# A change to a kernel

A Trainium2 kernel in raw Bass. Each change is traced through the code before it is run; then its result is given, and at the end why.

## The inputs

From the reference program:

~~~python
kernel_name = 'mk_seq_postln_d1_jaxref_r4_b56138'
_drawn_inputs = setup_inputs
def setup_inputs(seed: int=0):
    np.random.seed(seed)
    _w = jnp.asarray
    def _L0_attn_setup():
        import jax, jax.numpy as jnp
        import numpy as np
        import math
        D_MODEL = 512
        NUM_HEADS = 16
        HEAD_DIM = D_MODEL // NUM_HEADS
        key = jax.random.key(seed)
        k_x, k_wqkv, k_bqkv, k_wo, k_bo = jax.random.split(key, 5)
        B, S = (2, 512)
        scale = 1.0 / math.sqrt(D_MODEL)
        return {'x': jax.random.normal(k_x, (B, S, D_MODEL), dtype=jnp.float32), 'w_qkv': jax.random.normal(k_wqkv, (3 * D_MODEL, D_MODEL), dtype=jnp.float32) * scale, 'b_qkv': jax.random.normal(k_bqkv, (3 * D_MODEL,), dtype=jnp.float32) * 0.01, 'w_out': jax.random.normal(k_wo, (D_MODEL, D_MODEL), dtype=jnp.float32) * scale, 'b_out': jax.random.normal(k_bo, (D_MODEL,), dtype=jnp.float32) * 0.01}
    _L0_attn_in = _L0_attn_setup()
    def _L0_ffn_setup():
        import jax, jax.numpy as jnp
        import numpy as np
        ZERO_POINT = 128.0
        def _dequant(wq, scale):
            return (wq.astype(jnp.float32) - ZERO_POINT) * scale[:, None]
        key = jax.random.key(seed)
        ks = jax.random.split(key, 7)
        H, I = (512, 2048)
        B, S = (2, 512)
        hidden_state = jax.random.normal(ks[0], (B, S, H), dtype=jnp.float32)
        gate_w = jax.random.randint(ks[1], (I, H), 0, 64, dtype=jnp.int32)
        up_w = jax.random.randint(ks[2], (I, H), 0, 64, dtype=jnp.int32)
        down_w = jax.random.randint(ks[3], (H, I), 0, 64, dtype=jnp.int32)
        gate_scale = jax.random.uniform(ks[4], (I,), dtype=jnp.float32) * 0.02
        up_scale = jax.random.uniform(ks[5], (I,), dtype=jnp.float32) * 0.02
        down_scale = jax.random.uniform(ks[6], (H,), dtype=jnp.float32) * 0.02
        return {'hidden_state': hidden_state, 'gate_w': gate_w, 'gate_scale': gate_scale, 'up_w': up_w, 'up_scale': up_scale, 'down_w': down_w, 'down_scale': down_scale}
    _L0_ffn_in = _L0_ffn_setup()
    _d = {'L0_attn_x': _L0_attn_in['x'], 'L0_attn_w_qkv': _L0_attn_in['w_qkv'], 'L0_attn_b_qkv': _L0_attn_in['b_qkv'], 'L0_attn_w_out': _L0_attn_in['w_out'], 'L0_attn_b_out': _L0_attn_in['b_out'], 'L0_ffn_gate_w': _L0_ffn_in['gate_w'], 'L0_ffn_gate_scale': _L0_ffn_in['gate_scale'], 'L0_ffn_up_w': _L0_ffn_in['up_w'], 'L0_ffn_up_scale': _L0_ffn_in['up_scale'], 'L0_ffn_down_w': _L0_ffn_in['down_w'], 'L0_ffn_down_scale': _L0_ffn_in['down_scale']}
    _x0 = _d['L0_attn_x']
    _d['L0_attn_x'] = jax.random.normal(jax.random.fold_in(jax.random.key(seed), 1), (4, 512, 512), dtype=_x0.dtype)
    del _x0
    return _d
def setup_inputs(seed=0):
    import zlib
    import numpy as np
    out = dict(_drawn_inputs(seed))
    spreads = {}
    factors = {}
    for name, (base, spread) in spreads.items():
        noise = np.random.default_rng([zlib.crc32(name.encode()), seed]).standard_normal(out[name].shape)
        drawn = base * np.exp(spread * noise) if base else spread * noise
        out[name] = jnp.asarray(drawn.astype(out[name].dtype))
    for name, factor in factors.items():
        out[name] = (out[name] * factor).astype(out[name].dtype)
    return out
~~~

## The kernel

This version passes the check below. Parts that the changes do not touch are left out, as marked.

~~~python
import concourse.bass as bass
from concourse import mybir
from contextlib import ExitStack
from itertools import chain
def postln_block_kernel(nc: bass.Bass, x, w_qkv, b_qkv, w_out, b_out, gate_w, gate_scale, up_w, up_scale,
                        down_w, down_scale, out):
    F32, F32R, I32, U32 = mybir.dt.float32, mybir.dt.float32r, mybir.dt.int32, mybir.dt.uint32
    BF16 = mybir.dt.bfloat16
    ALU, ACT = mybir.AluOpType, mybir.ActivationFunctionType
    P = 128
    B, S, D = x.shape
    HD = 32
    H = D // HD
    I = gate_w.shape[0]
    ND = D // P
    NT = S // P
    NI = I // P
    HG = P // HD
    NG = H // HG
    NE = 3 * D
    QH = NT // 2
    GROUPS = B * NG
    SCALE = float(HD) ** -0.5
    EPS = 1e-5
    ZERO_POINT = 128.0
    EXACT = 257
    FLOOR = -3.0e38
    TPR = 4
    STEPS = 16
    SCORE_STEPS = {0: (0, (2,)), 3: (0, (3,)), 8: (1, (0, 1))}
    PER_GROUP = len(SCORE_STEPS)
    MAX_STEPS = {0: (0, 2, (0, 1, 2, 3)), 3: (0, 3, (0, 1)), 4: (0, 3, (2, 3)),
                 8: (1, 0, (0, 1, 2, 3)), 9: (1, 1, (0, 1)), 10: (1, 1, (2, 3))}
    EXP_STEPS = {1: (0, 2, (0, 1)), 2: (0, 2, (2, 3)), 4: (0, 3, (0, 1)), 5: (0, 3, (2, 3)),
                 9: (1, 0, (0, 1)), 10: (1, 0, (2, 3)), 11: (1, 1, (0, 1)), 13: (1, 1, (2, 3))}
    def tasks_of(hf):
        pairs = [(hf, kb, heads, (QH * hf, QH * hf + 1)) for kb in range(QH * hf + 1) for heads in ((0, 1), (2, 3))]
        return pairs + [(hf, QH * hf + 1, tuple(range(HG)), (QH * hf + 1,))]
    TASKS = tasks_of(0) + tasks_of(1)
    BLOCKS = len(TASKS)
    TASK_STEPS = [0, 0, 2, 8, 8, 10, 10, 12, 12, 15]
    PRODUCTS = [(0, 1), (2,), (3, 4), (5, 6), (7, 8), (9,)]
    PRODUCT_STEPS = [8, 8, 12, 12, STEPS, STEPS]
    INVERSE_STEP = 15
    SLOTS = 6
    X_STEPS = [4, 4, 6, 6]
    W_TILES = [(kind, n) for n in range(2) for kind in "qk"] + [("v", t) for t in range(NT)] + [
        (kind, n) for n in range(2, NG) for kind in "qk"] + [("o", n) for n in range(ND)]
    NW = len(W_TILES)
    W_STEPS = {(0, 4): 8, (0, 7): 9, (1, 2): 12, (1, 4): 10, (1, 7): 11, (1, 9): 13, (1, 13): 14, (2, 2): 15}
    W_ORDER = list(range(8)) + [W_STEPS[at] for at in sorted(W_STEPS)]
    def w_tile(kind, n):
        return W_TILES.index((kind, n))
    def w_row(i):
        kind, n = W_TILES[i]
        return "qkvo".index(kind) * D + n * P
    MM = 3 * ND
    LAST = B - 1
    EVEN = [8, 0, 0, 4, 0, 4, 8, 0, 6, 0, 6, 0, 6, 0, 0, 6]
# ... lines 60 to 72 left out
        before = [("o", b - 1, t) for t in range(QH, NT)] if b > 0 else []
# ... lines 74 to 80 left out
    def tasks_at(s):
        return [i for i in range(BLOCKS) if TASK_STEPS[i] == s]
    def products_at(s):
        return [m for m in range(len(PRODUCTS)) if PRODUCT_STEPS[m] == s]
    def x_at(G, s):
        return [t for t in range(NT) if X_STEPS[t] == s] if G % NG == 2 else []
    FILLING = [filling(G) for G in range(GROUPS)]
    ENDED = {}
# ... lines 89 to 92 left out
    WORK = 3
    PLACE = {}
    class Banks:
        def __init__(self):
            self.uses, self.ended, self.busy, self.now = [0] * WORK, list(range(-WORK, 0)), {}, 0
        def start(self, job):
            free = [i for i in range(WORK) if i not in self.busy.values()]
            i = min(free, key=lambda n: self.ended[n])
            PLACE[job] = (i, self.uses[i])
            self.uses[i] += 1
            self.busy[job] = i
        def end(self, job):
            self.now += 1
            self.ended[self.busy.pop(job)] = self.now
        def whole(self, *jobs):
            for job in jobs:
                self.start(job)
                self.end(job)
        def part(self, jobs, done, count):
            for n in range(done, done + count):
                if n % MM == 0:
                    self.start(jobs[n // MM])
                if n % MM == MM - 1:
                    self.end(jobs[n // MM])
# ... lines 117 to 135 left out
    y1_dram = nc.dram_tensor("y1_scratch", (B * S, D), F32, kind="Internal").ap()
    gate_short = nc.dram_tensor("gate_short", (I, D), BF16, kind="Internal").ap()
    up_short = nc.dram_tensor("up_short", (I, D), BF16, kind="Internal").ap()
    down_short = nc.dram_tensor("down_short", (D, I), BF16, kind="Internal").ap()
# ... lines 140 to 145 left out
    gate_v = gate_w.rearrange("(i p) d -> i p d", p=P)
    up_v = up_w.rearrange("(i p) d -> i p d", p=P)
    down_v = down_w.rearrange("(t p) (r c) -> r t p c", p=P, c=TPR * P)
    FIRST_PIECES = [("g", 0), ("u", 0), ("g", 1), ("u", 1)] + [("d", 0, t) for t in range(ND)]
    def pieces_at(i):
        r, t = i // TPR + 1, i % TPR
        return ([("g", i + 2), ("u", i + 2)] if i + 2 < NI else []) + [("d", r, t) if r < NI // TPR else ("y", t)]
    PIECES = FIRST_PIECES + [p for i in range(NI) for p in pieces_at(i)]
    WEIGHTS = [p for p in PIECES if p[0] != "y"]
    INTS = 2
    HIDS = NT
    SHIFTS = 2
    CHUNKS = NI // TPR
    TURNS = list(range(9)) + [("y", 0)] + list(range(9, 12)) + [("y", 2)] + list(range(12, NI))
    LOADS = len(scan_v) * B
    PER_SCAN = 2
    SCAN_FIRST = 2
    SCAN_AT = [(SCAN_FIRST, 10), (SCAN_FIRST, 14)] + [(SCAN_FIRST + n, s) for n in range(1, LOADS) for s in (6, 14)]
    def of_batch(view, b):
        return view[bass.ds(b, 1)].rearrange("o p t d -> (o p) t d")
    ctx = ExitStack()
    with ctx:
        def sb(name, shape, dt=F32, where=ctx):
            return where.enter_context(nc.sbuf_tensor(name, shape, dt))
        def sem(name):
            return ctx.enter_context(nc.semaphore(name))
# ... lines 172 to 184 left out
        minus_zero = sb("minus_zero", [P, 1])
# ... lines 186 to 212 left out
        P_WIDTH = [(qb + 1) * P for qb in range(NT)]
# ... lines 214 to 227 left out
        w_int = sb("w_int", [P, INTS, D], I32, ffn)
# ... lines 229 to 231 left out
        SPARE = D - 2 * NI
# ... lines 233 to 238 left out
        w_shift = sb("w_shift", [P, SHIFTS, D], F32, ffn)
# ... lines 240 to 246 left out
        exact_weights, wide_weights = (gateT, upT, downT), (gateT_wide, upT_wide, downT_wide)
        bank = [ctx.enter_context(nc.psum_tensor(f"bank{i}", [P, 512], F32)) for i in range(8)]
# ... lines 249 to 266 left out
        score_full = [sem(f"score_full{j}") for j in range(HG)]
# ... lines 268 to 287 left out
        fw_loaded = [sem(f"fw_loaded{i}") for i in range(INTS)]
        fw_shifted = sem("fw_shifted")
        short_ready = [sem(f"short_ready{r}") for r in range(CHUNKS)]
        staged = [[sem(f"staged_{kind}{r}") for r in range(CHUNKS)] for kind in "gud"]
        piece_full = sem("piece_full")
        fw_placed = sem("fw_placed")
# ... lines 294 to 314 left out
        def wait_alone(eng, sem, value):
            value = eng.to_reg(value) if not isinstance(value, int) else value
            eng.wait_ge(consts_ready, 1)
            eng.wait_ge(sem, value)
        def turns_of(ahead):
            return TURNS if ahead else list(range(NI))
        def piece_place(piece, weights):
            gateT, upT, downT = weights
            kind, n = piece[:2]
            if kind == "g":
                return gateT[:, :, n * P:(n + 1) * P]
            if kind == "u":
                return upT[:, :, n * P:(n + 1) * P]
            if kind == "d":
                return downT[:, TPR * n:TPR * (n + 1), piece[2] * P:(piece[2] + 1) * P]
            return yT_next[:, n, :].rearrange("p (t q) -> p t q", t=NT)
        def full_by(n, weights):
            return n + 1 if weights is wide_weights else sum(piece[0] == "y" for piece in PIECES[:n + 1])
        def piece_evicted(piece):
            if piece[0] == "y":
                return yT_kept, piece[1] + 1
            return fw_placed, WEIGHTS.index(piece) + 1
        def wait_full(eng, *job):
            i, n = PLACE[job]
            eng.wait_ge(work_full[i], n + 1)
        def wait_drained(eng, *job):
            i, n = PLACE[job]
            eng.wait_ge(work_drained[i], n + 1)
        def bank_of(*job):
            return work[PLACE[job][0]]
        def drained_of(*job):
            return work_drained[PLACE[job][0]]
        def evict_task(eng, G, i, copy):
            wait_full(eng, "t", G, i)
            copy(probsT[:, (G * BLOCKS + i) % SLOTS, :], bank_of("t", G, i)[:, :]).then_inc(drained_of("t", G, i), 1)
        def residual(b):
            return scan_buf if b == LAST else z_tok
        block = ctx.enter_context(nc.Block())
        @block.sync
        def _(sp):
            def load_w(i):
                kind, n = W_TILES[i]
                src = w_out[n * P:(n + 1) * P, :] if kind == "o" else w_qkv[w_row(i):w_row(i) + P, :]
                sp.dma_start(w_stage[:, i, :], src).then_inc(w_loaded[i], 16)
            def load_x(t):
                sp.dma_start(x_tok[:, t, :], x_v[0][:, t, :]).then_inc(x_first[t], 16)
# ... lines 361 to 375 left out
            def load_x_ahead(b):
                for t in range(NT):
                    wait_full(sp, "x", b - 1, t)
                if b < B:
                    sp.dma_start(x_tok[:, :, :], x_v[b]).then_inc(x_loaded, 16)
                else:
                    sp.wait_ge(y1_stored, 16 * NT)
                    sp.dma_start(x_tok[:, :, :], y1_v[0]).then_inc(x_loaded, 16)
            load_x_ahead(1)
            def store_y1(b):
                for t in range(NT):
                    sp.wait_ge(y1_done, b * NT + t + 1)
                    sp.dma_start(y1_v[b][:, t, :], z_tok[:, t, :]).then_inc(y1_stored, 16)
            def load_scan(n):
                if n == 0:
                    wait_full(sp, "w", NW - 1)
                else:
                    sp.wait_ge(scanned, n * PER_SCAN)
                sp.dma_start(scan_buf[:, :, :].bitcast(I32),
                             scan_v[n % len(scan_v)][n // len(scan_v)]).then_inc(scan_loaded, 16)
            def load_piece(m):
                kind, n = WEIGHTS[m][:2]
                if m >= INTS:
                    sp.wait_ge(fw_shifted, m - INTS + 1)
                src = gate_v[n] if kind == "g" else up_v[n] if kind == "u" else down_v[n, WEIGHTS[m][2]]
                sp.dma_start(w_int[:, m % INTS, :], src).then_inc(fw_loaded[m % INTS], 16)
            def load_short(r):
                sp.wait_ge(short_ready[r], 48)
                rows = slice(r * TPR * P, (r + 1) * TPR * P)
                for c in range(ND):
                    cols = slice(c * P, (c + 1) * P)
                    sp.dma_start(stage[r][:, 0, c, :], gate_short[rows, cols], transpose=True).then_inc(staged[0][r], 16)
                for c in range(ND):
                    cols = slice(c * P, (c + 1) * P)
                    sp.dma_start(stage[r][:, 1, c, :], up_short[rows, cols], transpose=True).then_inc(staged[1][r], 16)
                for t in range(TPR):
                    cols = slice((r * TPR + t) * P, (r * TPR + t + 1) * P)
                    sp.dma_start(stage[r][:, 2, t, :], down_short[:, cols], transpose=True).then_inc(staged[2][r], 16)
            for G in range(GROUPS):
                b, g = divmod(G, NG)
                if SCAN_FIRST <= G < SCAN_FIRST + LOADS:
                    load_scan(G - SCAN_FIRST)
                if g == 2 and b == LAST:
                    sp.wait_ge(scanned, LOADS * PER_SCAN)
                    sp.dma_start(scan_buf[:, :, :], x_v[b]).then_inc(z_loaded, 16)
                if g == 2 and b + 2 <= B:
                    load_x_ahead(b + 2)
                if g == 3 and b > 0:
                    store_y1(b - 1)
                    if b < LAST:
                        sp.wait_ge(y1_stored, b * (16 * NT))
                        sp.dma_start(z_tok[:, :, :], x_v[b]).then_inc(z_loaded, 16)
            wait_full(sp, "o", LAST - 1, NT - 1)
            load_short(0)
            load_short(1)
            for j in range(HG):
                sp.wait_ge(score_full[j], GROUPS * PER_GROUP)
            with nc.allow_non_contiguous_dma(reason="a scale per partition"):
                sp.dma_start(g_scale[:, :], gate_scale.rearrange("(c p) -> p c", p=P)).then_inc(scales_loaded, 16)
                sp.dma_start(u_scale[:, :], up_scale.rearrange("(c p) -> p c", p=P)).then_inc(scales_loaded, 16)
            sp.dma_start(d_scale[:, :], down_scale.partition_broadcast(P)).then_inc(scales_loaded, 16)
            for t in range(NT):
                wait_full(sp, "x", B, t)
            sp.dma_start(x_tok[:, :, :], y1_v[1]).then_inc(y_loaded, 16)
            for m in range(INTS):
                load_piece(m)
            for t in range(NT):
                wait_drained(sp, "o", B - 1, t)
            load_short(2)
            for m in range(INTS, len(WEIGHTS)):
                if m == INTS + len(FIRST_PIECES) + 6:
                    for t in range(TPR):
                        sp.wait_ge(*piece_evicted(("g", t)))
                        sp.wait_ge(*piece_evicted(("u", t)))
                        sp.wait_ge(*piece_evicted(("d", 0, t)))
                    load_short(3)
                load_piece(m)
            store_y1(B - 1)
            sp.wait_ge(y1_stored, 16 * B * NT)
            sp.dma_start(z_tok[:, :, :], y1_v[0]).then_inc(r_loaded, 16)
            def store_out(b):
                for t in range(NT):
                    wait_alone(sp, out_done, b * NT + t + 1)
                    sp.dma_start(of_batch(out_v, b)[:, t, :], z_tok[:, t, :]).then_inc(out_stored, 16)
            def ffn_batch(b, ahead):
                if ahead:
                    wait_alone(sp, yT_kept, b * ND)
                    sp.dma_start(x_tok[:, :, :], of_batch(y1_v, b + 1)).then_inc(y_loaded, 16)
                store_out(b - 1)
                wait_alone(sp, out_stored, b * (16 * NT))
                sp.dma_start(z_tok[:, :, :], of_batch(y1_v, b)).then_inc(r_loaded, 16)
# ... lines 467 to 472 left out
        def _(pool):
# ... lines 474 to 476 left out
            nc.gpsimd.memset(minus_zero[:, :], -ZERO_POINT)
            nc.gpsimd.memset(half_power[:, :], -0.5).then_inc(pool_step, 1)
            pool.wait_ge(pool_step, 1)
            nc.gpsimd.affine_select(out=ident[:, :], in_=ident[:, :], compare_op=ALU.not_equal, fill=1.0, base=0,
                                    pattern=[[-1, P]], channel_multiplier=1)
            nc.gpsimd.affine_select(out=causal[:, S - P:S], in_=causal[:, S - P:S], compare_op=ALU.is_ge, fill=FLOOR,
                                    base=0, pattern=[[-1, P]], channel_multiplier=1).then_inc(consts_ready, 1)
            def root(b, var, rstd):
                pool.wait_ge(var, b + 1)
                nc.gpsimd.tensor_tensor(ln_rstd[:, :], ln_var[:, :], half_power[:, :], ALU.pow).then_inc(rstd, 1)
            def apply_norm(b, t):
                if t == 0:
                    root(b, var_done, rstd_done)
                    wait_alone(pool, rstd_done, b + 1)
                nc.gpsimd.tensor_scalar(z_tok[:, t, :], z_tok[:, t, :], ln_mv[:, t, 0:1], ln_rstd[:, t:t + 1],
                                        ALU.subtract, ALU.mult).then_inc(y1_done, 1)
            def att_lo(G):
                b, g = divmod(G, NG)
                pool.wait_ge(att_hi_done, G + 1)
                nc.gpsimd.tensor_tensor(attT_lo[b % 2][:, g, :], attT[:, :], attT_hi[b % 2][:, g, :].bitcast(F32),
                                        ALU.subtract).then_inc(att_ready, 1)
            def widen_inverse(G):
                wait_alone(pool, inv_done, 2 * (G + 1))
                nc.gpsimd.tensor_copy(inv_wide[:, :, :, :], inv_sum[:, :, :].unsqueeze(3).broadcast_to(
                    (P, NT, HG, HD))).then_inc(inv_widened, 1)
            def add_bias(b):
                pool.wait_ge(bias_o_loaded, 16)
                pool.wait_ge(z_loaded, b * 16 + 16)
                for t in range(NT):
                    last = nc.gpsimd.tensor_tensor(residual(b)[:, t, :], residual(b)[:, t, :], bias_o[:, :], ALU.add)
                last.then_inc(res_ready, 1)
            def shorten(n):
                r, kind = divmod(n, 3)
                part = slice(r * TPR * P, (r + 1) * TPR * P)
                if kind == 0:
                    nc.gpsimd.dma_start(gate_short[part, :], gate_w[part, :]).then_inc(short_ready[r], 16)
                if kind == 1:
                    nc.gpsimd.dma_start(up_short[part, :], up_w[part, :]).then_inc(short_ready[r], 16)
                if kind == 2:
                    nc.gpsimd.dma_start(down_short[:, part], down_w[:, part]).then_inc(short_ready[r], 16)
            def choose_path():
                pool.wait_ge(scan_rows_done, 1)
                nc.gpsimd.tensor_reduce(scan_top[:, :], scan_rows[:, :], mybir.AxisListType.XYZWC, ALU.max).then_inc(scan_top_done, 1)
                pool.wait_ge(scan_top_done, 1)
                nc.gpsimd.tensor_scalar(wide_flag[:, :], scan_top[:, :], 0.0, None, ALU.is_gt).then_inc(scan_done, 1)
            for G in range(GROUPS):
                b, g = divmod(G, NG)
# ... lines 524 to 530 left out
                if g == 2 and b > 0:
                    for t in range(NT):
                        apply_norm(b - 1, t)
                if g == 0 and b > 0:
                    add_bias(b - 1)
            add_bias(LAST)
            att_lo(GROUPS - 1)
            for t in range(NT):
                apply_norm(B - 1, t)
            with pool.Fori(0, B - 1) as b:
                root(b, var2_done, rstd2_done)
            for t in range(NT):
                pool.wait_ge(var2_done, B + t)
                nc.gpsimd.tensor_tensor(ln_rstd[:, t:t + 1], ln_var[:, t:t + 1], half_power[:, t:t + 1],
                                        ALU.pow).then_inc(rstd2_done, 1)
        @block.scalar
        def _(act):
            act.wait_ge(consts_ready, 1)
            nc.scalar.activation(ln_rstd[:, :], half_power[:, :], ACT.Exp).then_inc(act_warm, 1)
            def w_hi(i):
                wait_full(act, "w", i)
                nc.scalar.activation(wT_hi[:, :, w_row(i):w_row(i) + P],
                                     bank_of("w", i)[:, :].rearrange("p (c e) -> p c e", c=ND),
                                     ACT.Copy).then_inc(w_hi_done, 1)
            def x_hi(b, t):
                wait_full(act, "x", b, t)
                nc.scalar.activation(xT_hi[:, :, t * P:(t + 1) * P],
                                     bank_of("x", b, t)[:, :].rearrange("p (c q) -> p c q", c=ND),
                                     ACT.Copy).then_inc(x_hi_done, 1)
            def exponential(G, qb, j):
                act.wait_ge(max_done, (G * NT + qb) * HG + j + 1)
                nc.scalar.activation(probs[qb][:, j, :], probs[qb][:, j, :], ACT.Exp, bias=neg_max[:, qb, j:j + 1],
                                     scale=-1.0, accum_out=row_sum[:, qb, j:j + 1]).then_inc(exp_done, 1)
            def keep_inverse(G):
                wait_full(act, "r", G)
                if G > 0:
                    act.wait_ge(att_ready, G)
                nc.scalar.activation(attT[:, :], bank_of("r", G)[:, :], ACT.Copy).then_inc(drained_of("r", G), 1)
            def att_hi(G):
                b, g = divmod(G, NG)
                act.wait_ge(normed, G + 1)
                nc.scalar.activation(attT_hi[b % 2][:, g, :], attT[:, :], ACT.Copy).then_inc(att_hi_done, 1)
            def scan(n):
                act.wait_ge(scan_loaded, (n // PER_SCAN + 1) * 16)
                w = NT // PER_SCAN
                t = n % PER_SCAN * w
                rows = scan_buf[:, t:t + w, :].rearrange("p t d -> p (t d)")
                nc.scalar.activation(rows, rows.bitcast(U32), ACT.Relu, bias=minus_exact[:, 0:1],
                                     accum_out=scan_sums[:, n:n + 1]).then_inc(scanned, 1)
# ... lines 580 to 614 left out
            att_hi(GROUPS - 1)
            def widen_piece(piece):
                kind = "gud".index(piece[0])
                if kind == 2:
                    r, t = piece[1:]
                    act.wait_ge(staged[kind][r], 16 * TPR)
                    nc.scalar.activation(downT[:, r * TPR + t, :], stage[r][:, kind, t, :], ACT.Identity,
                                         bias=minus_zero[:, 0:1]).then_inc(piece_evicted(piece)[0], 1)
                else:
                    r, t = divmod(piece[1], TPR)
                    act.wait_ge(staged[kind][r], 16 * ND)
                    nc.scalar.activation(piece_place(piece, exact_weights), stage[r][:, kind, :, t * P:(t + 1) * P],
                                         ACT.Identity, bias=minus_zero[:, 0:1]).then_inc(piece_evicted(piece)[0], 1)
            def evict_piece(n, weights):
                if weights is exact_weights and PIECES[n][0] != "y":
                    widen_piece(PIECES[n])
                    return
                act.wait_ge(piece_full, full_by(n, weights))
                nc.scalar.activation(piece_place(PIECES[n], weights),
                                     piece_bank[n % 2][:, :].rearrange("p (c e) -> p c e", c=TPR),
                                     ACT.Copy).then_inc(piece_evicted(PIECES[n])[0], 1)
            def gate_out(b, i, bank):
                act.wait_ge(gate_full, b * NI + i + 1)
                nc.scalar.activation(silu[:, i % 2, :], bank[:, :], ACT.Silu,
                                     scale=g_scale[:, i:i + 1]).then_inc(silu_done, 1)
            def hidden_hi(b, i):
                act.wait_ge(hid_done, b * NI + i + 1)
                nc.scalar.activation(hid_hi[:, i % HIDS, :], hid[:, i % 2, :], ACT.Copy).then_inc(hid_hi_done, 1)
            def y_hi(b):
                act.wait_ge(up_full, (b + 1) * NI)
                for c in range(ND):
                    act.wait_ge(yT_kept, b * ND + c + 1)
                    nc.scalar.activation(xT_hi[:, c, :], yT_next[:, c, :], ACT.Copy).then_inc(yT_hi_done, 1)
            def first_batch(weights):
                for n in range(len(FIRST_PIECES)):
                    if n == 0:
                        wait_full(act, "k", GROUPS - 1)
                    if FIRST_PIECES[n] == ("d", 0, 0):
                        wait_full(act, "o", B - 1, NT - 1)
                        act.wait_ge(res_ready, B)
                    evict_piece(n, weights)
                act.wait_ge(scales_loaded, 48)
                n = len(FIRST_PIECES)
                for i in range(NI):
                    gate_out(0, i, gate_acc[0])
                    hidden_hi(0, i)
                    for m in range(len(pieces_at(i))):
                        evict_piece(n + m, weights)
                    n += len(pieces_at(i))
            act.wait_ge(scan_done, 1)
            wide = act.value_load(wide_flag[0:1, 0:1], min_val=0, max_val=1)
            with act.If(wide < 1):
                first_batch(exact_weights)
            with act.If(wide > 0):
                first_batch(wide_weights)
            y_hi(0)
            def ffn_batch(b, ahead):
                turns = turns_of(ahead)
                for n, i in enumerate(turns):
                    if isinstance(i, tuple):
                        for c in (i[1], i[1] + 1):
                            act.wait_ge(yT_full, (b - 1) * ND + c + 1)
                            nc.scalar.activation(yT_next[:, c, :], (gate_acc, up_acc)[c % 2][n % 2][:, :],
                                                 ACT.Copy).then_inc(yT_kept, 1)
                    else:
                        gate_out(b, i, gate_acc[n % 2])
                        hidden_hi(b, i)
                if ahead:
                    y_hi(b)
# ... lines 684 to 687 left out
        def _(dve):
            nc.vector.memset(ln_stat[:, :, :], 0.0)
            nc.vector.memset(ln_mv[:, :, :], 0.0).then_inc(d_done, 1)
            dve.wait_ge(consts_ready, 1)
            def w_lo(i):
                dve.wait_ge(w_hi_done, W_ORDER.index(i) + 1)
                cols = slice(w_row(i), w_row(i) + P)
                nc.vector.tensor_tensor(wT_lo[:, :, cols], bank_of("w", i)[:, :].rearrange("p (c e) -> p c e", c=ND),
                                        wT_hi[:, :, cols].bitcast(F32), ALU.subtract).then_inc(drained_of("w", i), 1)
            def x_lo(b, t):
                dve.wait_ge(x_hi_done, b * NT + t + 1)
                tok = slice(t * P, (t + 1) * P)
                nc.vector.tensor_tensor(xT_lo[:, :, tok], bank_of("x", b, t)[:, :].rearrange("p (c q) -> p c q", c=ND),
                                        xT_hi[:, :, tok].bitcast(F32), ALU.subtract).then_inc(drained_of("x", b, t), 1)
            def queries_or_keys(kind, G):
                wait_full(dve, kind, G)
                chunk = "qk".index(kind) * NG + G % NG
                nc.vector.tensor_scalar((q_sb, k_sb)["qk".index(kind)][G % 2][:, :], bank_of(kind, G)[:, :],
                                        bias_qk[:, chunk:chunk + 1], None, ALU.add).then_inc(drained_of(kind, G), 1)
            def values(b, t):
                wait_full(dve, "v", b, t)
                nc.vector.tensor_tensor(v_tok[b % 2][:, t, :], bank_of("v", b, t)[:, :], bias_v[:, :],
                                        ALU.add).then_inc(drained_of("v", b, t), 1)
            def tile_max(G, qb, j):
                w = P_WIDTH[qb]
                first = P_WIDTH[0] if qb == 1 else 0
                dve.wait_ge(score_full[j], G * PER_GROUP + max(qb - 1, 0) + 1)
                nc.vector.tensor_tensor_reduce(
                    out=probs[qb][:, j, :], in0=score[j][:, first:first + w], in1=causal[:, S - w:S], scale=-SCALE, scalar=-FLOOR,
                    op0=ALU.add, op1=ALU.min, accum_out=neg_max[:, qb, j:j + 1]).then_inc(max_done, 1)
            def inverse_sum(G, hf):
                qbs = slice(QH * hf, QH * (hf + 1))
                dve.wait_ge(exp_done, (G * NT + QH * (hf + 1)) * HG)
                nc.vector.reciprocal(inv_sum[:, qbs, :], row_sum[:, qbs, :]).then_inc(inv_done, 1)
            def normalise(G):
                wait_drained(dve, "r", G)
                dve.wait_ge(pv_full, G + 1)
                nc.vector.tensor_tensor(attT[:, :], pv_acc[:, :], attT[:, :], ALU.mult).then_inc(normed, 1)
            def statistics(b, t, stat, mv):
                nc.vector.bn_stats(ln_stat[:, t, :], z_tok[:, t, :]).then_inc(stat, 1)
                wait_alone(dve, stat, b * NT + t + 1)
                nc.vector.bn_aggr(ln_mv[:, t, :], ln_stat[:, t, :]).then_inc(mv, 1)
            def variance(b, mv, var):
                dve.wait_ge(mv, (b + 1) * NT)
                nc.vector.tensor_scalar(ln_var[:, :], ln_mv[:, :, 1], EPS, None, ALU.add).then_inc(var, 1)
            def apply_norm(b, t, rstd, done):
                dve.wait_ge(rstd, b + 1)
                nc.vector.tensor_scalar(z_tok[:, t, :], z_tok[:, t, :], ln_mv[:, t, 0:1], ln_rstd[:, t:t + 1],
                                        ALU.subtract, ALU.mult).then_inc(done, 1)
            def outputs(b, t):
                wait_full(dve, "o", b, t)
                if t == 0:
                    dve.wait_ge(res_ready, b + 1)
                    if b == LAST:
                        dve.wait_ge(y1_stored, 16 * b * NT)
                nc.vector.tensor_tensor(z_tok[:, t, :], bank_of("o", b, t)[:, :], residual(b)[:, t, :],
                                        ALU.add).then_inc(drained_of("o", b, t), 1)
            def output_statistics(b, t):
                wait_drained(dve, "o", b, t)
                statistics(b, t, stat_done, mv_done)
            def take(job):
                if job[0] in "qk":
                    queries_or_keys(*job)
                if job[0] == "v":
                    values(*job[1:])
                if job[0] == "o":
                    outputs(*job[1:])
            def shift_piece(m):
                dve.wait_ge(fw_loaded[m % INTS], 16 * (m // INTS + 1))
                if m >= SHIFTS:
                    dve.wait_ge(*piece_evicted(WEIGHTS[m - SHIFTS]))
                nc.vector.tensor_scalar(w_shift[:, m % SHIFTS, :], w_int[:, m % INTS, :], -ZERO_POINT, None,
                                        ALU.add).then_inc(fw_shifted, 1)
            x_lo(0, 0)
            w_lo(0)
            x_lo(0, 1)
            x_lo(0, 2)
            x_lo(0, 3)
            w_lo(1)
            dve.wait_ge(bias_qk_loaded, 16)
            take(("q", 0))
            take(("k", 0))
# ... lines 770 to 781 left out
            for G in range(GROUPS):
                b, g = divmod(G, NG)
                if G == GROUPS - 1:
                    dve.wait_ge(scanned, LOADS * PER_SCAN)
                    nc.vector.tensor_reduce(scan_rows[:, :], scan_sums[:, :], mybir.AxisListType.X, ALU.max).then_inc(scan_rows_done, 1)
                for s in range(STEPS):
                    for job in ENDED.get(G * STEPS + s, []):
# ... lines 789 to 815 left out
            def hidden(b, i, bank):
                dve.wait_ge(up_full, b * NI + i + 1)
                dve.wait_ge(silu_done, b * NI + i + 1)
                nc.vector.scalar_tensor_tensor(out=hid[:, i % 2, :], in0=bank[:, :], scalar=u_scale[:, i:i + 1],
                                               in1=silu[:, i % 2, :], op0=ALU.mult, op1=ALU.mult).then_inc(hid_done, 1)
                dve.wait_ge(hid_hi_done, b * NI + i + 1)
                nc.vector.tensor_tensor(hid_lo[:, i % HIDS, :], hid[:, i % 2, :], hid_hi[:, i % HIDS, :].bitcast(F32),
                                        ALU.subtract).then_inc(hid_ready, 1)
            def y_lo(b):
                for c in range(ND):
                    dve.wait_ge(yT_hi_done, b * ND + c + 1)
                    nc.vector.tensor_tensor(xT_lo[:, c, :], yT_next[:, c, :], xT_hi[:, c, :].bitcast(F32),
                                            ALU.subtract).then_inc(yT_done, 1)
            def drain_down(b, t):
                dve.wait_ge(down_full, (b + 1) * NI - (NT - 1 - t if isinstance(b, int) and b == LAST else 0))
                nc.vector.tensor_tensor(d_scaled[:, t, :], down_acc[t][:, :], d_scale[:, :], ALU.mult).then_inc(d_done, 1)
            def add_residual(b, t):
                dve.wait_ge(d_done, b * NT + t + 2)
                nc.vector.tensor_tensor(z_tok[:, t, :], d_scaled[:, t, :], z_tok[:, t, :], ALU.add).then_inc(z2_done, 1)
                dve.wait_ge(z2_done, b * NT + t + 1)
                statistics(b, t, stat2_done, mv2_done)
            def finish(b):
                dve.wait_ge(r_loaded, b * 16 + 16)
                for t in range(NT):
                    add_residual(b, t)
                    yield
                variance(b, mv2_done, var2_done)
                yield
                for t in range(NT):
                    apply_norm(b, t, rstd2_done, out_done)
                    yield
            variance(B - 1, mv_done, var_done)
            for m in range(len(FIRST_PIECES)):
                shift_piece(m)
            m = len(FIRST_PIECES)
            dve.wait_ge(scales_loaded, 48)
            for i in range(NI):
                hidden(0, i, up_acc[0])
                for piece in pieces_at(i):
                    if piece in WEIGHTS:
                        shift_piece(m)
                        m += 1
            y_lo(0)
            for t in range(NT):
                drain_down(0, t)
            def ffn_batch(b, ahead):
                steps = finish(b - 1)
                for n, i in enumerate(turns_of(ahead)):
                    if not isinstance(i, tuple):
                        hidden(b, i, up_acc[n % 2])
                        next(steps, None)
                if ahead:
                    y_lo(b)
                    for t in range(NT):
                        drain_down(b, t)
            with dve.Fori(1, B - 1) as b:
                ffn_batch(b, True)
            ffn_batch(B - 1, False)
            dve.wait_ge(r_loaded, LAST * 16 + 16)
            for t in range(NT):
                drain_down(LAST, t)
                add_residual(LAST, t)
                dve.wait_ge(mv2_done, LAST * NT + t + 1)
                nc.vector.tensor_scalar(ln_var[:, t:t + 1], ln_mv[:, t, 1:2], EPS, None, ALU.add).then_inc(var2_done, 1)
                if t > 0:
                    apply_norm(LAST + t - 1, t - 1, rstd2_done, out_done)
# ... lines 882 to 885 left out
            def bank_for(*job):
                i, n = PLACE[job]
                if n > 0:
                    pe.wait_ge(work_drained[i], n)
                return work[i]
            def full_of(*job):
                return work_full[PLACE[job][0]]
            def transpose_weights(i):
                pe.wait_ge(w_loaded[i], 16)
                acc = bank_for("w", i)
                for c in range(ND):
                    last = nc.tensor.transpose(acc[:, c * P:(c + 1) * P], w_stage[:, i, c * P:(c + 1) * P], ident[:, :])
                last.then_inc(full_of("w", i), 1)
            def transpose_x(b, t):
                if b == 0:
                    pe.wait_ge(x_first[t], 16)
                elif t == 0:
                    pe.wait_ge(x_loaded, b * 16)
                acc = bank_for("x", b, t)
                for c in range(ND):
                    last = nc.tensor.transpose(acc[:, c * P:(c + 1) * P], x_tok[:, t, c * P:(c + 1) * P], ident[:, :])
                last.then_inc(full_of("x", b, t), 1)
# ... lines 908 to 964 left out
            def products(job):
                if job[0] in "qk":
                    return project(*job)
                return project_values(*job[1:]) if job[0] == "v" else project_out(*job[1:])
# ... lines 969 to 984 left out
            def transpose_task(G, i):
                hf, kb, heads, qbs = TASKS[i]
                if i == 0 or TASKS[i - 1][0] != hf:
                    pe.wait_ge(exp_done, (G * NT + QH * hf + 1) * HG + HG // 2)
                elif i == 1 or TASKS[i - 2][0] != hf:
                    pe.wait_ge(exp_done, (G * NT + QH * hf + 2) * HG)
                acc = bank_for("t", G, i)
                blocks = [(j, qb) for j in heads for qb in qbs]
                for m, (j, qb) in enumerate(blocks):
                    last = nc.tensor.transpose(acc[:, m * P:(m + 1) * P], probs[qb][:, j, kb * P:(kb + 1) * P],
                                               ident[:, :])
                last.then_inc(full_of("t", G, i), 1)
# ... lines 997 to 1016 left out
            def transpose_inverse(G):
                acc = bank_for("r", G)
                pe.wait_ge(inv_widened, G + 1)
                for qb in range(NT):
                    last = nc.tensor.transpose(acc[:, qb * P:(qb + 1) * P],
                                               inv_wide[:, qb, :, :].rearrange("p j d -> p (j d)"), ident[:, :])
                last.then_inc(full_of("r", G), 1)
# ... lines 1024 to 1077 left out
                def transpose_y(b, c, acc):
                    if c == 0:
                        pe.wait_ge(y_loaded, b * 16)
                    for t in range(NT):
                        last = nc.tensor.transpose(acc[:, t * P:(t + 1) * P], x_tok[:, t, c * P:(c + 1) * P], ident[:, :])
                    return last
# ... lines 1084 to 1099 left out
                def gate_up(b, i, n, arrived):
                    cols = slice(i * P, (i + 1) * P)
                    for kind, w, acc, full in (("g", w_gate, gate_acc, gate_full), ("u", w_up, up_acc, up_full)):
                        if isinstance(b, int) and b == 0:
                            pe.wait_ge(*piece_evicted((kind, i)))
                        for c in range(ND):
                            if i == 0 and kind == "g":
                                arrived(c)
                            nc.tensor.matmul(acc[n][:, :], w[:, c, cols], form(xT_hi[:, c, :]), start=c == 0, stop=False)
                            last = nc.tensor.matmul(acc[n][:, :], w[:, c, cols], form(xT_lo[:, c, :]), start=False, stop=c == ND - 1)
                        last.then_inc(full, 1)
                def down_block(b, i, t):
                    tok = slice(t * P, (t + 1) * P)
                    nc.tensor.matmul(down_acc[t][:, :], form(hid_hi[:, i % HIDS, tok]), w_down[:, i, :], start=i == 0, stop=False)
                    return nc.tensor.matmul(down_acc[t][:, :], form(hid_lo[:, i % HIDS, tok]), w_down[:, i, :], start=False,
                                            stop=i == NI - 1)
                def down(b, i):
                    pe.wait_ge(hid_ready, b * NI + i + 1)
                    if i == 0:
                        pe.wait_ge(d_done, b * NT + 1)
                        if isinstance(b, int) and b == 0:
                            for t in range(NT):
                                wait_drained(pe, "o", B - 1, t)
                            pe.wait_ge(normed, GROUPS)
                    for t in range(NT):
                        last = down_block(b, i, t)
                    last.then_inc(down_full, 1)
# ... lines 1127 to 1147 left out
                def ffn_batch(b, ahead):
                    turns = turns_of(ahead)
                    for n, i in enumerate(turns):
                        if n >= 2:
                            before = turns[n - 2]
                            if isinstance(before, tuple):
                                pe.wait_ge(yT_kept, b * ND + before[1] + 2)
                            else:
                                pe.wait_ge(hid_done, b * NI + before + 1)
                        if isinstance(i, tuple):
                            for c in (i[1], i[1] + 1):
                                transpose_y(b + 1, c, (gate_acc, up_acc)[c % 2][n % 2]).then_inc(yT_full, 1)
                            continue
                        gate_up(b, i, n % 2, lambda c: pe.wait_ge(yT_done, (b - 1) * ND + c + 1))
                        if i >= 1 and (ahead or i - 1 < NI - NT):
                            down(b, i - 1)
                    if ahead:
                        down(b, NI - 1)
# ... lines 1166 to 1183 left out
_INS = ['L0_attn_x', 'L0_attn_w_qkv', 'L0_attn_b_qkv', 'L0_attn_w_out', 'L0_attn_b_out', 'L0_ffn_gate_w',
        'L0_ffn_gate_scale', 'L0_ffn_up_w', 'L0_ffn_up_scale', 'L0_ffn_down_w', 'L0_ffn_down_scale']
def kernel(**inputs):
# ... lines 1187 to 1192 left out
    for name in _INS:
        a = _np.ascontiguousarray(inputs[name])
        arrays[f"in_{name}_dram"] = a
        args.append(nc.dram_tensor(f"in_{name}_dram", a.shape, _mybir.dt.from_np(a.dtype), kind="ExternalInput").ap())
    shape = inputs['L0_attn_x'].shape
    args.append(nc.dram_tensor("out_0_dram", shape, _mybir.dt.float32, kind="ExternalOutput").ap())
# ... lines 1199 to 1202 left out
~~~

## The check

Each version is built for the chip and then run in the instruction-level simulator with its race detector on. The run must end, and the outputs must be finite and agree with the reference within bounds. A version can fail by a data race, a semaphore race, a deadlock, NaN or inf, wrong values, a read of memory that it has not written, or a refusal by the build. The simulator fills memory that was never written with NaN and refuses most reads of bytes that still belong to an earlier tile.

## Change 1, to the kernel above

~~~diff
--- before.py
+++ after.py
@@ -393,12 +393,6 @@
                     sp.wait_ge(scanned, n * PER_SCAN)
                 sp.dma_start(scan_buf[:, :, :].bitcast(I32),
                              scan_v[n % len(scan_v)][n // len(scan_v)]).then_inc(scan_loaded, 16)
-            def load_piece(m):
-                kind, n = WEIGHTS[m][:2]
-                if m >= INTS:
-                    sp.wait_ge(fw_shifted, m - INTS + 1)
-                src = gate_v[n] if kind == "g" else up_v[n] if kind == "u" else down_v[n, WEIGHTS[m][2]]
-                sp.dma_start(w_int[:, m % INTS, :], src).then_inc(fw_loaded[m % INTS], 16)
             def load_short(r):
                 sp.wait_ge(short_ready[r], 48)
                 rows = slice(r * TPR * P, (r + 1) * TPR * P)
@@ -421,13 +415,13 @@
                 if g == 2 and b + 2 <= B:
                     load_x_ahead(b + 2)
                 if g == 3 and b > 0:
+                    if b == LAST:
+                        wait_full(sp, "o", LAST - 1, NT - 1)
+                        load_short(0)
                     store_y1(b - 1)
                     if b < LAST:
                         sp.wait_ge(y1_stored, b * (16 * NT))
                         sp.dma_start(z_tok[:, :, :], x_v[b]).then_inc(z_loaded, 16)
-            wait_full(sp, "o", LAST - 1, NT - 1)
-            load_short(0)
-            load_short(1)
             for j in range(HG):
                 sp.wait_ge(score_full[j], GROUPS * PER_GROUP)
             with nc.allow_non_contiguous_dma(reason="a scale per partition"):
@@ -437,19 +431,15 @@
             for t in range(NT):
                 wait_full(sp, "x", B, t)
             sp.dma_start(x_tok[:, :, :], y1_v[1]).then_inc(y_loaded, 16)
-            for m in range(INTS):
-                load_piece(m)
+            load_short(1)
             for t in range(NT):
                 wait_drained(sp, "o", B - 1, t)
             load_short(2)
-            for m in range(INTS, len(WEIGHTS)):
-                if m == INTS + len(FIRST_PIECES) + 6:
-                    for t in range(TPR):
-                        sp.wait_ge(*piece_evicted(("g", t)))
-                        sp.wait_ge(*piece_evicted(("u", t)))
-                        sp.wait_ge(*piece_evicted(("d", 0, t)))
-                    load_short(3)
-                load_piece(m)
+            for t in range(TPR):
+                sp.wait_ge(*piece_evicted(("g", t)))
+                sp.wait_ge(*piece_evicted(("u", t)))
+                sp.wait_ge(*piece_evicted(("d", 0, t)))
+            load_short(3)
             store_y1(B - 1)
             sp.wait_ge(y1_stored, 16 * B * NT)
             sp.dma_start(z_tok[:, :, :], y1_v[0]).then_inc(r_loaded, 16)
@@ -537,6 +527,15 @@
             att_lo(GROUPS - 1)
             for t in range(NT):
                 apply_norm(B - 1, t)
+            for j in range(HG):
+                pool.wait_ge(score_full[j], GROUPS * PER_GROUP)
+            for m in range(len(WEIGHTS)):
+                if m >= INTS:
+                    pool.wait_ge(*piece_evicted(WEIGHTS[m - INTS]))
+                    pool.wait_ge(fw_loaded[m % INTS], 16 * (m // INTS))
+                kind, n = WEIGHTS[m][:2]
+                src = gate_v[n] if kind == "g" else up_v[n] if kind == "u" else down_v[n, WEIGHTS[m][2]]
+                nc.gpsimd.dma_start(w_int[:, m % INTS, :], src).then_inc(fw_loaded[m % INTS], 16)
             with pool.Fori(0, B - 1) as b:
                 root(b, var2_done, rstd2_done)
             for t in range(NT):
@@ -625,10 +624,23 @@
                     act.wait_ge(staged[kind][r], 16 * ND)
                     nc.scalar.activation(piece_place(piece, exact_weights), stage[r][:, kind, :, t * P:(t + 1) * P],
                                          ACT.Identity, bias=minus_zero[:, 0:1]).then_inc(piece_evicted(piece)[0], 1)
+            def shift_piece(m):
+                act.wait_ge(fw_loaded[m % INTS], 16 * (m // INTS + 1))
+                if m >= SHIFTS:
+                    act.wait_ge(piece_full, PIECES.index(WEIGHTS[m - SHIFTS]) + 1)
+                nc.scalar.activation(w_shift[:, m % SHIFTS, :], w_int[:, m % INTS, :], ACT.Identity,
+                                     bias=minus_zero[:, 0:1]).then_inc(fw_shifted, 1)
             def evict_piece(n, weights):
                 if weights is exact_weights and PIECES[n][0] != "y":
                     widen_piece(PIECES[n])
                     return
+                if PIECES[n] == ("y", 0):
+                    for kind in range(3):
+                        act.wait_ge(staged[kind][2], 16 * ND)
+                if weights is wide_weights and PIECES[n] in WEIGHTS:
+                    m = WEIGHTS.index(PIECES[n]) + 1
+                    if m < len(WEIGHTS):
+                        shift_piece(m)
                 act.wait_ge(piece_full, full_by(n, weights))
                 nc.scalar.activation(piece_place(PIECES[n], weights),
                                      piece_bank[n % 2][:, :].rearrange("p (c e) -> p c e", c=TPR),
@@ -666,6 +678,7 @@
             with act.If(wide < 1):
                 first_batch(exact_weights)
             with act.If(wide > 0):
+                shift_piece(0)
                 first_batch(wide_weights)
             y_hi(0)
             def ffn_batch(b, ahead):
@@ -752,12 +765,6 @@
                     values(*job[1:])
                 if job[0] == "o":
                     outputs(*job[1:])
-            def shift_piece(m):
-                dve.wait_ge(fw_loaded[m % INTS], 16 * (m // INTS + 1))
-                if m >= SHIFTS:
-                    dve.wait_ge(*piece_evicted(WEIGHTS[m - SHIFTS]))
-                nc.vector.tensor_scalar(w_shift[:, m % SHIFTS, :], w_int[:, m % INTS, :], -ZERO_POINT, None,
-                                        ALU.add).then_inc(fw_shifted, 1)
             x_lo(0, 0)
             w_lo(0)
             x_lo(0, 1)
@@ -845,16 +852,9 @@
                     apply_norm(b, t, rstd2_done, out_done)
                     yield
             variance(B - 1, mv_done, var_done)
-            for m in range(len(FIRST_PIECES)):
-                shift_piece(m)
-            m = len(FIRST_PIECES)
             dve.wait_ge(scales_loaded, 48)
             for i in range(NI):
                 hidden(0, i, up_acc[0])
-                for piece in pieces_at(i):
-                    if piece in WEIGHTS:
-                        shift_piece(m)
-                        m += 1
             y_lo(0)
             for t in range(NT):
                 drain_down(0, t)
~~~

### Trace

1. Hunks in order.
 - SP: `load_piece` is deleted.
 - SP: `load_short(0)` moves into the G loop (`g == 3`, `b == LAST`), ahead of `store_y1(b - 1)`.
 - SP: `load_short(1)` moves behind the x_tok load. The weight loop goes, leaving 12 waits on `fw_placed` and `load_short(3)`.
 - Pool: 48 DMAs into `w_int` signal `fw_loaded[0..1]`, after 4 waits on `score_full`.
 - ACT: a new `shift_piece` (w_int to w_shift, `fw_shifted`), new waits on `staged[kind][2]` at `("y", 0)`, and calls in the wide path.
 - DVE: `shift_piece` and all its calls go, with their waits on `fw_loaded` and `fw_placed`.

2. Sizes: B=4, LAST=3, NG=4, GROUPS=16, NI=16, ND=NT=TPR=4, INTS=SHIFTS=2. WEIGHTS has 16+16+16 = 48 entries. No allocation changes. Gate, up and down weights are drawn in 0..63, below `EXACT = 257`. The scan should therefore give `wide_flag` 0, and the run takes `first_batch(exact_weights)`.

3. Pool loads: can two DMAs share a slot or a semaphore?
 - m=0 and m=1 go to slots 0 and 1 without slot waits.
 - m=2 waits `fw_placed` >= 1 and `fw_loaded[0]` >= 16. m=3 waits `fw_placed` >= 2 and `fw_loaded[1]` >= 16.
 - m=24 waits `fw_placed` >= 23 and `fw_loaded[0]` >= 192, which is 12 completed loads.
 - m=47 waits `fw_placed` >= 46 and `fw_loaded[1]` >= 368, which is 23 loads.
 
 Each slot has one DMA in flight. The Trainium skill's rule of one semaphore per in-flight slot, with the full increment awaited, holds. The destination is SBUF, int32 to int32, and POOL may issue plain copies.

4. Does the first `w_int` load overwrite attention data that may share its bytes? The overlay is in left-out lines. SP used to hold the four `score_full` waits and `x(B,t)` full. Pool now holds the same `score_full` waits at `GROUPS * PER_GROUP` = 48. It has also passed `apply_norm(B - 1, t)`, whose `root` waits `var_done` >= 4. That follows all `outputs(LAST, t)`, hence the last projections on PE, and `att_ready`, `normed` and `inv_widened`. `x_at` places x jobs in groups with G % 4 == 2, so x(B,t) precedes the last group on PE. Pool's own `add_bias(LAST)` reads are ordered through `res_ready`, DVE and `var_done`. Pool's knowledge is no weaker on the printed lines.

5. Can pool block the first batch, or be blocked by it? Its loads need `fw_placed`, which ACT raises in either branch. In the exact branch `widen_piece` waits only `staged[..]`, and `gate_out` and `hidden_hi` need PE and DVE. None of these needs `var2` or `rstd2`, the pool work behind the loads. DVE's `finish(0)` comes only in `ffn_batch(1)`. By then ACT has placed all 48 pieces and pool can proceed. No cycle.

6. Who still waits on `fw_shifted` in the exact branch, where nobody raises it now? SP's `load_piece` waits are gone with the function. `transpose_piece` is left out. However, `full_by` counts only "y" pieces for exact weights, so PE does not transpose weight pieces there. The y pieces have `y_loaded` as their source. Whether a y transpose also waits `fw_shifted` cannot be read, and nothing printed suggests it.

7. `load_short(0)` at G=15: what ordering is lost? Between the new place and the old one stood only `store_y1(LAST - 1)`, with waits `y1_done` >= 9..12. `wait_full(sp, "o", LAST - 1, NT - 1)` stays in front, and so does `short_ready[0]` >= 48. That o job orders PE's reads of batch 2's attT_hi[0] and attT_lo[0], and through `att_ready` the ACT and pool accesses. Batch 3 uses parity 1. What y1_done added concerns z_tok and the normalisation. The definition of `stage` is left out, so an overlap there cannot be excluded, but none is visible.

8. Could waiting for `short_ready[0]` before storing y1 of batch 2 form a cycle? DVE `outputs(LAST, 0)` waits `y1_stored` >= 192, so it depends on SP. The `shorten` calls belong to pool's G loop (left-out lines). Outputs of LAST need `att_ready` of group 15, which comes from `att_lo(GROUPS - 1)` after that loop. Pool's shortening therefore never sits behind the store. The cycle does not close.

9. `load_short(1)` is issued later, with more waits ahead. ACT first needs chunk 1 at ("d",1,0), in i=0. SP reaches the load after x(B,t) full, with no dependence on ACT's first batch. `load_short(2)` keeps its drained waits.

10. `load_short(3)`: the highest wait is ("u",3), index 12, so `fw_placed` >= 13. ("d",0,3) is index 7. Chunk 0's twelve pieces are then all read by ACT, and the old 14 shifted pieces had added only DVE work. ACT needs chunk 3 first at ("d",3,0), i=8, far past 13 placed pieces. No deadlock, and any reuse of stage[0] is ordered.

11. New ACT waits at ("y",0), i=12: `staged[kind][2]` >= 64. Each kind has four transposes of 16, so 64 is reached exactly. In the exact branch chunk 2 was already widened at i<=9. The early `return` precedes the check only for non-y pieces, so it is a satisfied wait.

12. The wide branch, though not run:
 - `shift_piece(0)` waits `fw_loaded[0]` >= 16, and piece 0 then shifts m=1.
 - At n=1, m=2 needs `fw_loaded[0]` >= 32, whose load needs `fw_placed` >= 1, and `piece_full` >= 1. Both are met by piece 0's eviction.
 - At n=46's end, u15 gives m=48, which is skipped.
 
 The w_int reuse chain runs shift, `fw_shifted`, PE, `piece_full`, ACT, `fw_placed`, pool. ACT reads int32 from SBUF and `minus_zero`, written by pool before `consts_ready`, which ACT awaits.

13. DVE lost its `fw_placed` waits. Do hid or d_scaled need them? hid[i%2] reuse is held by `hid_hi_done`. hid_lo slot i%4 is held by `up_full`, since PE runs earlier `down` blocks before later gate_up blocks. Before `drain_down(0, t)`, `y_lo(0)` waits `yT_hi_done`, which follows every ACT widening. Ordered.

14. SP's tail: `store_y1(3)` waits y1_done 13..16, and the z_tok reload waits `y1_stored` >= 256. Neither used fw_shifted. In the exact branch the final loads m=46 and m=47 have no reader and no later writer of w_int in the printed lines. In that branch no `wait_ge` asks for their counts, and they touch nothing afterwards. Tail handling is left out.

15. Weighing: the riskiest new access is the pool DMA into `w_int`. It is closed by `root(b, var_done, rstd_done)` with the `score_full` waits for the first loads, and by `pool.wait_ge(fw_loaded[m % INTS], 16 * (m // INTS))` for reuse. The remaining risks are the unseen placement of stage[0] and the two unawaited final loads. The exact computation is unchanged, so a pass is forecast.

Verdict before the run: it passes the check (chance of passing: 82 in 100).

### Result

The version passed the check. It also gave the right result on a Trainium2 chip.

## Why change 1 passed

A near version failed with a data race:

~~~text
RaceCondition: Single-core race (core 0)
WRITE(w_int) without proper synchronization with prior op WRITE(w_int) that updates fw_loaded0 to 16, but this WRITE only waited on fw_loaded0 >= 0. Both are SDMA packets (numbered per (queue, engine) ring, over the whole run, in the order their producers registered them): prior is packets on SWDGE queue 0 (qPoolDynamic) engines 0,1,2,3,4,5,6,7,8,9,10,11,12,13,14,15 (#12 on engine 0); current is packets on SWDGE queue 0 (qPoolDynamic) engines 0,1,2,3,4,5,6,7,8,9,10,11,12,13,14,15 (#14 on engine 0): same ring (engine 0), but no packet from #12 up to (not including) #14 carries DMB or WB, and a  [cut]
[cut]
~~~

From that version to this one:

~~~diff
--- before.py
+++ after.py
@@ -533,4 +533,5 @@
                 if m >= INTS:
                     pool.wait_ge(*piece_evicted(WEIGHTS[m - INTS]))
+                    pool.wait_ge(fw_loaded[m % INTS], 16 * (m // INTS))
                 kind, n = WEIGHTS[m][:2]
                 src = gate_v[n] if kind == "g" else up_v[n] if kind == "u" else down_v[n, WEIGHTS[m][2]]
@@ -634,4 +635,7 @@
                     widen_piece(PIECES[n])
                     return
+                if PIECES[n] == ("y", 0):
+                    for kind in range(3):
+                        act.wait_ge(staged[kind][2], 16 * ND)
                 if weights is wide_weights and PIECES[n] in WEIGHTS:
                     m = WEIGHTS.index(PIECES[n]) + 1
~~~

The weak place is reuse of `w_int` by the new Pool loads. The old SP loads waited `fw_shifted`, which DVE raised only after `fw_loaded`, so a landed load preceded each rewrite of its slot.

After the change the exact branch has no reader of `w_int`. `widen_piece` waits `staged[kind][r]`, reads `stage` and raises `fw_placed`. So `pool.wait_ge(*piece_evicted(WEIGHTS[m - INTS]))` says nothing about whether the earlier load has landed.

`pool.wait_ge(fw_loaded[m % INTS], 16 * (m // INTS))` supplies that: m=2 waits for 16, m=47 for 368, with one load per slot in flight.

The near version lacks this line. Its message gives WRITE(w_int) after WRITE(w_int), the prior raising `fw_loaded0` to 16 and the current having waited for 0. The pair is likely m=0 and m=2, since packets #12 and #14 leave room for m=1. The message adds that the shared ring carries no barrier between them. The Trainium skill's page on DMA states the deciding rule: the same queue or engine does not order two DMAs, and the completion semaphore does.

The `("y", 0)` wait is not tied to this message. In the exact branch it is already met, and the wide branch was not run.

The trace in hindsight. The forecast was right. Step 3 decided it, with the `fw_loaded` wait and correct values 16, 192 and 368. It did not say that exact-branch `fw_placed` is unrelated to `w_int`, which is why that wait is needed.

Step 12 is false at "At n=46's end, u15 gives m=48": `PIECES[46]` is `("y", 0)`, and u15 is at n=48.

Step 12's chain through PE rests on left-out `transpose_piece`. Steps 4 and 7 rest on unprinted overlays, step 6 on `transpose_piece`, step 8 on Pool's left-out loop lines, and step 13 on left-out first-batch PE lines.

The run settles, for the path taken, the doubts over `stage[0]`, a y transpose waiting `fw_shifted`, and the two final unawaited loads. The wide branch stays not run.

To carry over. When a buffer's loads move to another queue and its reader now runs in one branch only, check for each branch that the semaphore guarding slot reuse still implies that the previous load has landed. If it does not, look for a wait on that load's own completion count.
